# A change to a kernel

A Trainium2 kernel in Tile. Each change is traced through the code before it is run; then its result is given, and at the end why.

## The kernel

This version passes the check below.

~~~python
import math
from contextlib import ExitStack
import numpy as np
import concourse.bass as bass
import concourse.tile as tile
from concourse import mybir
from concourse._compat import with_exitstack
F32 = mybir.dt.float32
F16 = mybir.dt.float16
AF = mybir.ActivationFunctionType
ALU = mybir.AluOpType
AX = mybir.AxisListType
PSUM = bass.MemoryType.PSUM
DRAM = bass.MemoryType.DRAM
H, D, C = 20, 8, 160
S, T, CE = 128, 77, 256
NIP, TT = 4, 73
NG, GH = 7, 3
GW = GH * T
SCALE = 1.0 / math.sqrt(D)
MROW = 96
KST = MROW + H
G = 4
NQ = G * S
TOK = G * T
NSTR = (3,2)
LAG = (10,12)
ACT_K = ()
PSB1 = {"A": 2, "B": 2, "M": 2}
PSB2 = {"A": 3, "B": 2, "M": 3}
def nheads(g):
    return min(GH, H - GH * g)
def tile_off(g, i):
    return 0 if i == 0 else nheads(g) * T - 128
def host_consts():
    kmask = np.zeros((72, GH), np.float32)
    for r in range(72):
        kmask[r, (r % 24) // D] = 1.0
    kind = np.zeros((H, NG, GW), np.float16)
    for h in range(H):
        g, j = divmod(h, GH)
        kind[h, g, j * T:(j + 1) * T] = -1.0
    vmask = np.zeros((128, 2, 2, 24), np.float32)
    vinit = np.zeros((128, NG, 2, 32), np.float32)
    for ty, g in ((0, 0), (1, NG - 1)):
        for i in range(2):
            for p in range(128):
                col = tile_off(g, i) + p
                if i == 1 and col < 128:
                    continue
                j = col // T
                vmask[p, ty, i, j * D:(j + 1) * D] = 1.0
    for g in range(NG):
        ty = 1 if g == NG - 1 else 0
        for i in range(2):
            for j in range(GH):
                jj = j if j < nheads(g) else 0
                vinit[:, g, i, 24 + j] = vmask[:, ty, i, jj * D]
    mv1 = np.zeros((128, H, 86), np.float16)
    mv1[:TT, :, 85] = 1.0
    vipm = np.zeros((80, H), np.float32)
    for n in range(NIP):
        for h in range(H):
            vipm[n * H + h, h] = 1.0
    ident = np.eye(128, dtype=np.float32)
    return {"c_kmask": kmask, "c_kind": kind, "c_vmask": vmask.reshape(128, -1), "c_vinit": vinit.reshape(128, -1),
            "c_mv1": mv1.reshape(128, -1), "c_vipm": vipm, "c_ident": ident, "c_ident16": ident.astype(np.float16)}
@with_exitstack
def xattn_kernel(ctx: ExitStack, tc: tile.TileContext, a: dict, out: bass.AP, layers=(0, 1, 2, 3)):
    nc = tc.nc
    x, ctx_t = a["x"], a["ctx_2048"]
    B = x.shape[0]
    NGRP = B // G
    NBT = min(B, 32)
    NA = B // NBT
    pools = {}
    def pool(name, bufs=1, space=None):
        kw = {"space": space} if space is not None else {}
        return ctx.enter_context(tc.tile_pool(name=name, bufs=bufs, **kw))
    cst = pool("cst")
    dram = pool("dram", 1, DRAM)
    pool_ps = ctx.enter_context(ExitStack())
    psum = pool_ps.enter_context(tc.tile_pool(name="psum0", bufs=2, space=PSUM))
    psb = {"M": 2}
    pro = ctx.enter_context(ExitStack())
    w = pro.enter_context(tc.tile_pool(name="wpro", bufs=2))
    def ps(tag, shape, dt=F32, name="m"):
        return psum.tile(shape, dt, name="ps_" + name, tag=tag, bufs=psb[tag])
    def ct(name, shape, dt=F32):
        return cst.tile(shape, dt, name=name, tag=name)
    ident = ct("ident", [128, 128])
    ident16 = ct("ident16", [128, 128], F16)
    kmask = ct("kmask", [72, GH])
    nc.sync.dma_start(kmask, a["c_kmask"])
    vmask = ct("vmask", [128, 2, 2, 24])
    vipm = ct("vipm", [80, H])
    fmask = ct("fmask", [S, 1])
    nc.sync.dma_start(ident, a["c_ident"])
    nc.sync.dma_start(ident16, a["c_ident16"])
    nc.sync.dma_start(vmask.rearrange("p a b c -> p (a b c)"), a["c_vmask"])
    nc.sync.dma_start(vipm, a["c_vipm"])
    nc.sync.dma_start(fmask, a["fside_S_0"].rearrange("(s o) -> s o", o=1))
    one16 = ct("one16", [128, 16, 1])
    nc.vector.memset(one16, 1.0)
    nc.scalar.preload_act_table_set("natural_log_exp_and_others")
    def load_w(W, transposed):
        kin = W.shape[1] if transposed else W.shape[0]
        nch = (kin + 127) // 128
        dst = w.tile([128, 2, C], F32, name="wld", tag="wld")
        if not transposed:
            for c in range(nch):
                n = min(128, kin - c * 128)
                nc.sync.dma_start(dst[:n, c, :], W[c * 128:c * 128 + n, :])
            return dst
        src = w.tile([128, 2, CE], F32, name="wsrc", tag="wsrc", bufs=1)
        nc.sync.dma_start(src[:, 0, :kin], W[0:128, :])
        nc.sync.dma_start(src[:32, 1, :kin], W[128:160, :])
        for c in range(nch):
            n = min(128, kin - c * 128)
            p_ = ps("M", [128, C])
            nc.tensor.transpose(p_[:n, 0:128], src[:, 0, c * 128:c * 128 + n], ident)
            nc.tensor.transpose(p_[:n, 128:160], src[:32, 1, c * 128:c * 128 + n], ident[:32, :32])
            nc.vector.tensor_copy(dst[:n, c, :], p_[:n])
        return dst
    names = {
        0: ("L0_xattn_to_q_w", "L0_xattn_to_k_w", "L0_xattn_to_v_w", "L0_xattn_to_out_w", "L0_xattn_to_out_b", False),
        1: ("L1_xattn_Wq", "L1_xattn_Wk", "L1_xattn_Wv", "L1_xattn_Wout", "L1_xattn_bout", False),
        2: ("L2_xattn_Wq", "L2_xattn_Wk", "L2_xattn_Wv", "L2_xattn_Wo", "L2_xattn_bo", True),
        3: ("L3_xattn_W_q", "L3_xattn_W_k", "L3_xattn_W_v", "L3_xattn_W_out", "L3_xattn_b_out", False),
    }
    wqh = ct("wqh", [128, 4, NG, 32], F16)
    wql = ct("wql", [128, 4, NG, 32], F16)
    wqr = ct("wqr", [96, 4, NG, 32], F16)
    for t_ in (wqh, wql, wqr):
        nc.gpsimd.memset(t_, 0.0)
    wkh = ct("wkh", [128, 2, 4 * C], F16)
    wkl = ct("wkl", [128, 2, 4 * C], F16)
    wvh = ct("wvh", [128, 2, 4 * C], F16)
    wvl = ct("wvl", [128, 2, 4 * C], F16)
    wo = ct("wo", [128, 3, 2, C])
    nc.gpsimd.memset(wo, 0.0)
    w3 = ct("w3", [128, C])
    w3r = ct("w3r", [128, G, C])
    nc.gpsimd.memset(w3r, 0.0)
    bias3 = ct("bias3", [S, C])
    def padq(t_, l, rows):
        return t_[rows, l, 0:6, 0:24], t_[rows, l, 6, 0:16]
    def gsplit(ap):
        return ap[:, 0:144].rearrange("p (g r) -> p g r", r=24), ap[:, 144:160]
    for l in (3, 0, 1, 2):
        nq, nk, nv, no, nb, tr = names[l]
        dq = load_w(a[nq], tr)
        m0, m1 = gsplit(dq[:, 0, :])
        r0, r1 = gsplit(dq[:32, 1, :])
        for (hi, lo, src_) in ((padq(wqh, l, slice(0, 128)), padq(wql, l, slice(0, 128)), (m0, m1)),):
            for k_ in range(2):
                nc.scalar.copy(hi[k_], src_[k_])
                nc.vector.tensor_tensor(lo[k_], src_[k_], hi[k_], ALU.subtract)
        rh0, rh1 = padq(wqr, l, slice(0, 32)), padq(wqr, l, slice(32, 64))
        rl = padq(wqr, l, slice(64, 96))
        for k_, src_ in enumerate((r0, r1)):
            nc.scalar.copy(rh0[k_], src_)
            nc.scalar.copy(rh1[k_], src_)
            nc.vector.tensor_tensor(rl[k_], src_, rh0[k_], ALU.subtract)
        for nm, hi, lo in ((nk, wkh, wkl), (nv, wvh, wvl)):
            dk = load_w(a[nm], tr)
            sl = slice(l * C, (l + 1) * C)
            nc.scalar.copy(hi[:, :, sl], dk)
            nc.vector.tensor_tensor(lo[:, :, sl], dk, hi[:, :, sl], ALU.subtract)
        if l == 3:
            nc.sync.dma_start(w3, a[no][0:128, :])
            for q_ in range(4):
                nc.sync.dma_start(w3r[32 * q_:32 * q_ + 32, q_, :], a[no][128:160, :])
            nc.sync.dma_start(bias3, a[nb].rearrange("(o c) -> o c", o=1).to_broadcast([S, C]))
        elif not tr:
            for g in range(NG):
                n = nheads(g) * D
                nc.sync.dma_start(wo[32 * (g % 4):32 * (g % 4) + n, l, g // 4, :], a[no][24 * g:24 * g + n, :])
            nc.sync.dma_start(wo[24:25, l, 0, :], a[nb].rearrange("(o c) -> o c", o=1))
        else:
            src = w.tile([128, 2, CE], F32, name="wsrc", tag="wsrc", bufs=1)
            nc.sync.dma_start(src[:, 0, :C], a[no][0:128, :])
            nc.sync.dma_start(src[:32, 1, :C], a[no][128:160, :])
            for g in range(NG):
                n = nheads(g) * D
                p_ = ps("M", [128, C])
                nc.tensor.transpose(p_[:n, 0:128], src[:, 0, 24 * g:24 * g + n], ident)
                nc.tensor.transpose(p_[:n, 128:160], src[:32, 1, 24 * g:24 * g + n], ident[:32, :32])
                nc.vector.tensor_copy(wo[32 * (g % 4):32 * (g % 4) + n, l, g // 4, :], p_[:n])
            nc.sync.dma_start(wo[24:25, l, 0, :], a[nb].rearrange("(o c) -> o c", o=1))
    ipnT = [ct(f"ipnT{i}", [128, 2, NA, 128], F16) for i in range(2)]
    kipd = [dram.tile([C + 8, B, NIP], F16, name=f"kipd{i}", tag=f"kipd{i}") for i in range(2)]
    vipd = dram.tile([NA, NIP, NBT, C], F32, name="vipd", tag="vipd")
    ipT = [w.tile([128, 2, NA, 128], F16, name=f"ipT{i}", bufs=1) for i in range(2)]
    if 3 in layers:
        wkip = load_w(a["L3_xattn_W_k_ip"], False)
        wvip = load_w(a["L3_xattn_W_v_ip"], False)
        wkiph = w.tile([128, 2, C], F16, name="wkiph", bufs=1)
        wkipl = w.tile([128, 2, C], F16, name="wkipl", bufs=1)
        wviph = w.tile([128, 2, C], F16, name="wviph", bufs=1)
        wvipl = w.tile([128, 2, C], F16, name="wvipl", bufs=1)
        for s_, h_, l_ in ((wkip, wkiph, wkipl), (wvip, wviph, wvipl)):
            nc.scalar.copy(h_, s_)
            nc.vector.tensor_tensor(l_, s_, h_, ALU.subtract)
        NT = NIP * NBT
        for i in range(2):
            nc.gpsimd.memset(ipT[i], 0.0)
            nc.gpsimd.memset(ipnT[i], 0.0)
        for ai in range(NA):
            ip = w.tile([128, CE], F32, name="ip", bufs=1)
            for n in range(NIP):
                nc.sync.dma_start(ip[n * NBT:(n + 1) * NBT, :], ctx_t[ai * NBT:(ai + 1) * NBT, TT + n, :])
            sq = w.tile([128, CE], F32, name="ipsq", bufs=1)
            nc.vector.tensor_tensor(sq[:NT], ip[:NT], ip[:NT], ALU.mult)
            ss = w.tile([128, 1], F32, name="ipss", bufs=1)
            nc.vector.tensor_reduce(ss[:NT], sq[:NT], AX.X, ALU.add)
            nc.vector.tensor_scalar(ss[:NT], ss[:NT], 1e-30, None, ALU.max)
            nc.scalar.activation(ss[:NT], ss[:NT], AF.Ln)
            nc.scalar.activation(ss[:NT], ss[:NT], AF.Exp, scale=0.5)
            nc.vector.tensor_scalar(ss[:NT], ss[:NT], 1e-12, None, ALU.max)
            rr = w.tile([128, 1], F32, name="iprr", bufs=1)
            nc.vector.reciprocal(rr[:NT], ss[:NT])
            ipn = w.tile([128, CE], F32, name="ipn", bufs=1)
            nc.vector.tensor_scalar(ipn[:NT], ip[:NT], rr[:NT], None, ALU.mult)
            for src_, dst_ in ((ip, ipT), (ipn, ipnT)):
                h_ = w.tile([128, 2, CE], F16, name="iphl", bufs=1)
                nc.scalar.copy(h_[:NT, 0], src_[:NT])
                nc.vector.tensor_tensor(h_[:NT, 1], src_[:NT], h_[:NT, 0], ALU.subtract)
                for i in range(2):
                    p_ = ps("M", [128, 2, 128], F16)
                    for c in range(2):
                        nc.tensor.transpose(p_[:, c, :NT], h_[:NT, i, c * 128:(c + 1) * 128], ident16[:NT, :NT])
                    nc.vector.tensor_copy(dst_[i][:, :, ai, :NT], p_[:, :, :NT])
        for m0, mn in ((0, 128), (128, 32)):
            p_ = ps("M", [128, NA, 128])
            k_ = 0
            for c in range(2):
                for wt, xt in ((wkiph, ipT[0]), (wkipl, ipT[0]), (wkiph, ipT[1])):
                    nc.tensor.matmul(p_[:mn], wt[:, c, m0:m0 + mn], xt[:, c], start=(k_ == 0), stop=(k_ == 5))
                    k_ += 1
            kh = w.tile([128, NA, NBT, NIP], F16, name="kiph", bufs=1)
            kl = w.tile([128, NA, NBT, NIP], F16, name="kipl", bufs=1)
            for ai in range(NA):
                pv_ = p_[:mn, ai, :NT].rearrange("p (n b) -> p b n", b=NBT)
                nc.scalar.copy(kh[:mn, ai], pv_)
                nc.vector.tensor_tensor(kl[:mn, ai], pv_, kh[:mn, ai], ALU.subtract)
            for i, t_ in enumerate((kh, kl)):
                fl = t_.rearrange("p a b n -> p (a b n)")
                nc.sync.dma_start(kipd[i][m0:m0 + mn].rearrange("r b n -> r (b n)"), fl[:mn])
                if mn == 32:
                    nc.sync.dma_start(kipd[i][C:C + 8].rearrange("r b n -> r (b n)"), fl[0:8])
        for ai in range(NA):
            p_ = ps("M", [128, C])
            k_ = 0
            for c in range(2):
                for wt, xt in ((wviph, ipT[0]), (wvipl, ipT[0]), (wviph, ipT[1])):
                    nc.tensor.matmul(p_, xt[:, c, ai, :], wt[:, c, :], start=(k_ == 0), stop=(k_ == 5))
                    k_ += 1
            vv = w.tile([128, C], F32, name="vipsb", bufs=1)
            nc.vector.tensor_copy(vv[:NT], p_[:NT])
            nc.sync.dma_start(vipd[ai].rearrange("n b c -> (n b) c"), vv[:NT])
    pro.close()
    pool_ps.close()
    kds = [[dram.tile([4 * C + 8, TOK], F16, name=f"kd{i}_{k}", tag=f"kd{i}_{k}") for k in range(2)] for i in range(NGRP)]
    vds = [dram.tile([TOK, 4 * C], F32, name=f"vd{i}", tag=f"vd{i}") for i in range(NGRP)]
    gds = [dram.tile([TT, 2, TOK], F16, name=f"gd{i}", tag=f"gd{i}") for i in range(NGRP)]
    xds = [dram.tile([S, G, C], F32, name=f"xd{i}", tag=f"xd{i}") for i in range(NGRP)]
    def xload(t_, src):
        nc.sync.dma_start(t_, src)
    def do_kv(gi):
        kd, vd = kds[gi], vds[gi]
        b0 = gi * G
        cf = ctx_t[b0:b0 + G].rearrange("b t f -> (b t) f")
        cx = w.tile([128, 3, CE], F32, name="cx", bufs=1)
        nc.sync.dma_start(cx[:, 0:2, :], cf[0:256].rearrange("(k p) f -> p k f", p=128))
        nc.sync.dma_start(cx[:52, 2, :], cf[256:308])
        ch = w.tile([128, 2, 3, CE], F16, name="ch", bufs=1)
        cT = [w.tile([128, 2, TOK], F16, name=f"cT{i}", bufs=1) for i in range(2)]
        for (n, sl) in ((128, slice(0, 2)), (52, slice(2, 3))):
            nc.gpsimd.tensor_copy(ch[:n, 0, sl], cx[:n, sl])
            nc.gpsimd.tensor_tensor(ch[:n, 1, sl], cx[:n, sl], ch[:n, 0, sl], ALU.subtract)
        for i in range(2):
            p_ = ps("M", [128, 2, TOK], F16, name="cT")
            for c in range(2):
                for k_, n in ((0, 128), (1, 128), (2, 52)):
                    nc.tensor.transpose(p_[:, c, k_ * 128:k_ * 128 + n], ch[:n, i, k_, c * 128:(c + 1) * 128], ident16[:n, :n])
            nc.scalar.copy(cT[i], p_)
        yield
        for m in range(5):
            p_ = ps("M", [128, TOK], name="kp")
            k_ = 0
            for c in range(2):
                for wt, xt in ((wkh, cT[0]), (wkl, cT[0]), (wkh, cT[1])):
                    nc.tensor.matmul(p_, wt[:, c, m * 128:(m + 1) * 128], xt[:, c], start=(k_ == 0), stop=(k_ == 5))
                    k_ += 1
            kh = w.tile([128, TOK], F16, name="kh")
            kl = w.tile([128, TOK], F16, name="kl")
            nc.scalar.copy(kh, p_)
            nc.vector.tensor_tensor(kl, p_, kh, ALU.subtract)
            nc.sync.dma_start(kd[0][m * 128:(m + 1) * 128, :], kh)
            nc.sync.dma_start(kd[1][m * 128:(m + 1) * 128, :], kl)
            if m == 4:
                nc.sync.dma_start(kd[0][640:648, :], kh[0:8])
                nc.sync.dma_start(kd[1][640:648, :], kl[0:8])
            yield
        for k_, n in ((0, 128), (1, 128), (2, 52)):
            vs = w.tile([128, 4 * C], F32, name="vs", bufs=1)
            for o0, on in ((0, 480), (480, 160)):
                p_ = ps("M", [128, 480], name="vp")
                i = 0
                for c in range(2):
                    for wt, xt in ((wvh, cT[0]), (wvl, cT[0]), (wvh, cT[1])):
                        nc.tensor.matmul(p_[:n, :on], xt[:, c, k_ * 128:k_ * 128 + n], wt[:, c, o0:o0 + on], start=(i == 0), stop=(i == 5))
                        i += 1
                nc.scalar.copy(vs[:n, o0:o0 + on], p_[:n, :on])
            nc.sync.dma_start(vd[k_ * 128:k_ * 128 + n, :], vs[:n])
            yield
        ai, bb = divmod(b0, NBT)
        p_ = ps("M", [TT, G, T], name="gram")
        for b in range(G):
            for part in range(2):
                k_ = 0
                for c in range(2):
                    for i, j in ((0, 0), (0, 1), (1, 0)):
                        lh = cT[i][:, c, b * T:b * T + TT]
                        if part == 0:
                            nc.tensor.matmul(p_[:, b, 0:TT], lh, cT[j][:, c, b * T:b * T + TT], start=(k_ == 0), stop=(k_ == 5))
                        else:
                            rh = ipnT[j][:, c, ai, :NIP * NBT].rearrange("p (n b) -> p n b", b=NBT)[:, :, bb + b]
                            nc.tensor.matmul(p_[:, b, TT:T], lh, rh, start=(k_ == 0), stop=(k_ == 5))
                        k_ += 1
        gg = w.tile([TT, 2, TOK], F16, name="gg", bufs=1)
        nc.scalar.copy(gg[:, 0], p_.rearrange("p b t -> p (b t)"))
        nc.vector.tensor_tensor(gg[:, 1], p_.rearrange("p b t -> p (b t)"), gg[:, 0], ALU.subtract)
        nc.sync.dma_start(gds[gi], gg)
    def nxt(lst):
        t_ = lst.pop(0)
        lst.append(t_)
        return t_
    def load_kblk(st, gi, l):
        kd, kb = kds[gi], kblks[st]
        nt = T if l < 3 else TT
        kc = w.tile([72, NG, TOK], F16, name="kc", tag="kc", bufs=1)
        for sl_, i in ((0, 0), (1, 1), (2, 0)):
            nc.sync.dma_start(kc[24 * sl_:24 * sl_ + 24], kd[i][l * C:l * C + 168, :].rearrange("(g r) t -> r g t", r=24))
        if l == 3:
            ki = w.tile([72, NG, G, NIP], F16, name="ki", tag=f"ki{st}", bufs=1)
            for sl_, i in ((0, 0), (1, 1), (2, 0)):
                nc.sync.dma_start(ki[24 * sl_:24 * sl_ + 24], kipd[i].rearrange("(g r) b n -> r g b n", r=24)[:, :, gi * G:gi * G + G, :])
        kcv = kc.rearrange("p g (b t) -> p b g t", b=G)
        for j in range(GH):
            ng = NG if j < 2 else NG - 1
            dst, src_, m_ = kb[0:72, :, 0:ng, j * T:j * T + nt], kcv[:, :, 0:ng, 0:nt], kmask[0:72, j:j + 1]
            if j in ACT_K:
                nc.scalar.activation(dst, src_, AF.Copy, scale=m_)
            else:
                nc.vector.tensor_scalar(dst, src_, m_, None, ALU.mult)
            if l == 3:
                nc.vector.tensor_scalar(kb[0:72, :, 0:ng, j * T + TT:(j + 1) * T], ki[:, 0:ng].rearrange("p g b n -> p b g n"), m_, None, ALU.mult)
        return kb
    def load_vblk(st, gi, l):
        vd, vb = vds[gi], vblks[st]
        vdv = vd.rearrange("(b t) c -> t b c", b=G)[:, :, l * C:(l + 1) * C]
        for i in range(2):
            vf = w.tile([128, G, C], F32, name="vf", bufs=2)
            if i == 0:
                nc.sync.dma_start(vf[0:77], vdv[0:77])
                nc.sync.dma_start(vf[77:128], vdv[0:51])
            else:
                nc.sync.dma_start(vf[0:51], vdv[26:77])
                nc.sync.dma_start(vf[51:128], vdv[0:77])
            for b in range(G):
                nc.gpsimd.tensor_tensor(
                    vb[:, b, 0:6, i, 0:24], vf[:, b, 0:144].rearrange("p (g r) -> p g r", r=24),
                    vmask[:, 0:1, i, :].to_broadcast([128, 6, 24]), ALU.mult)
            nc.gpsimd.tensor_tensor(vb[:, :, 6, i, 0:16], vf[:, :, 144:160], vmask[:, 1:2, i, 0:16].to_broadcast([128, G, 16]), ALU.mult)
        return vb
    def do_q(st, xs, l):
        xhl = w.tile([128, G, 352], F16, name="xhl", tag=f"xhl{st}", bufs=1)
        xT = w.tile([128, 3, NQ], F16, name="xT", tag=f"xT{st}", bufs=1)
        pA_ = ps("M", [128, 2, NQ], F16, name="xTa")
        pB_ = ps("M", [96, NQ], F16, name="xTb")
        for b2 in range(0, G, 2):
            bs = slice(b2, b2 + 2)
            nc.scalar.copy(xhl[:, bs, 0:128], xs[:, bs, 0:128])
            nc.scalar.copy(xhl[:, bs, 256:288], xs[:, bs, 128:160])
            nc.gpsimd.tensor_tensor(xhl[:, bs, 128:256], xs[:, bs, 0:128], xhl[:, bs, 0:128], ALU.subtract)
            nc.gpsimd.tensor_tensor(xhl[:, bs, 288:320], xs[:, bs, 128:160], xhl[:, bs, 256:288], ALU.subtract)
            nc.gpsimd.tensor_copy(xhl[:, bs, 320:352], xhl[:, bs, 256:288])
            for b in range(b2, b2 + 2):
                for i in range(2):
                    nc.tensor.transpose(pA_[:, i, b * S:(b + 1) * S], xhl[:, b, i * 128:(i + 1) * 128], ident16)
                nc.tensor.transpose(pB_[:, b * S:(b + 1) * S], xhl[:, b, 256:352], ident16)
        nc.scalar.copy(xT[:, 0:2], pA_)
        nc.vector.tensor_copy(xT[0:96, 2], pB_)
        yield
        qs = qss[st]
        qhl = w.tile([128, 2, 2, NQ], F16, name="qhl", tag=f"qhl{st}", bufs=1)
        for hf in range(2):
            gs = range(4 * hf, min(NG, 4 * hf + 4))
            n = 32 * len(gs)
            pq = ps("M", [128, NQ], name="q")
            for k_, (wt, rows, sl_) in enumerate(((wqh, 128, 0), (wql, 128, 0), (wqh, 128, 1), (wqr, 96, 2))):
                for g in gs:
                    c0 = 32 * (g % 4)
                    nc.tensor.matmul(pq[c0:c0 + 32, :], wt[:rows, l, g, :], xT[:rows, sl_, :], start=(k_ == 0), stop=(k_ == 3))
            nc.scalar.copy(qhl[:n, 0, hf], pq[:n])
            nc.vector.tensor_tensor(qhl[:n, 1, hf], pq[:n], qhl[:n, 0, hf], ALU.subtract)
        for gb in range(4):
            nh = 2 if gb < 3 else 1
            for slot, t_ in ((0, 0), (1, 0), (2, 1)):
                if nh == 2:
                    nc.sync.dma_start(qs[24 * slot:24 * slot + 24, gb:gb + 5:4, :], qhl[32 * gb:32 * gb + 24, t_, :, :])
                else:
                    nc.sync.dma_start(qs[24 * slot:24 * slot + 24, gb, :], qhl[32 * gb:32 * gb + 24, t_, 0, :])
        yield
    def do_max(st, qs, kb, l, ipS=None):
        nt = T if l < 3 else TT
        for b2 in range(0, G, 2):
            m16 = w.tile([128, 2, H], F16, name="m16", tag=f"m16{st}", bufs=2)
            for b in range(b2, b2 + 2):
                for i in range(4):
                    gs = range(2 * i, min(NG, 2 * i + 2))
                    nh = sum(nheads(g) for g in gs)
                    pa = ps("A", [128, 2 * GW], name="A")
                    for k_, g in enumerate(gs):
                        wd = nheads(g) * T
                        nc.tensor.matmul(pa[:, k_ * GW:k_ * GW + wd], qs[0:96, g, b * S:(b + 1) * S], kb[0:96, b, g, 0:wd], start=True, stop=True)
                    v = pa[:, 0:nh * T].rearrange("p (h t) -> p h t", t=T)
                    nc.vector.tensor_reduce(m16[:, b - b2, 6 * i:6 * i + nh], v[:, :, 0:nt], AX.X, ALU.max)
                    if ipS is not None:
                        nc.scalar.copy(ipS[:, b, 6 * i:6 * i + nh, :], v[:, :, TT:T])
                if b % 2 == 0:
                    yield
            pm = ps("M", [H, 2, S], F16, name="mT")
            for k_ in range(2):
                nc.tensor.transpose(pm[:, k_, :], m16[:, k_, :], ident16)
            mT = w.tile([H, 2 * S], F16, name="mT", tag=f"mT{st}", bufs=2)
            nc.scalar.copy(mT, pm.rearrange("p b s -> p (b s)"))
            nc.sync.dma_start(qs[MROW:KST, :, b2 * S:(b2 + 2) * S], mT[:, None, :].to_broadcast([H, NG, 2 * S]))
            yield
    def do_layer(st, gi, l, xs, xn):
        kb = load_kblk(st, gi, l)
        vb = load_vblk(st, gi, l)
        yield
        yield from do_q(st, xs, l)
        qs = qss[st]
        yield from do_max(st, qs, kb, l)
        pv = None
        for b in range(G):
            if b % 2 == 0:
                pv = nxt(pvs)
                at = w.tile([128, 2, 2, S], F32, name="at", tag=f"at{st}", bufs=1)
            for hf in range(2):
                gs = list(range(4 * hf, min(NG, 4 * hf + 4)))
                for i in range(2):
                    pb = ps("B", [128, 4, S], name="B")
                    for k_, g in enumerate(gs):
                        o = tile_off(g, i)
                        nc.tensor.matmul(pb[:, k_, :], kb[0:KST, b, g, o:o + 128], qs[0:KST, g, b * S:(b + 1) * S], start=True, stop=True)
                    P = w.tile([128, 4, S], F32, name="P", tag=f"P{st}", bufs=2)
                    nc.scalar.activation(P[:, 0:len(gs)], pb[:, 0:len(gs)], AF.Exp, scale=SCALE)
                    for k_, g in enumerate(gs):
                        c0 = 32 * (g % 4)
                        nc.tensor.matmul(pv[c0:c0 + 27, b % 2, hf, :], vb[:, b, g, i, 0:27], P[:, k_, :], start=(i == 0), stop=(i == 1))
            yield
            if b % 2 == 1:
                t1 = w.tile([128, 512], F32, name="t1", tag=f"t1{st}", bufs=1)
                nc.vector.transpose(t1, pv.rearrange("p b h s -> p (b h s)"))
                rd = w.tile([128, 16, 3], F32, name="rd", tag=f"rd{st}", bufs=2)
                tv = t1.rearrange("p (k r) -> p k r", r=32)
                nc.vector.reciprocal(rd, tv[:, :, 24:27])
                tn_ = tv[:, :, 0:24].rearrange("p k (j d) -> p k j d", d=D)
                nc.gpsimd.tensor_tensor(tn_, tn_, rd[:, :, :, None].to_broadcast([128, 16, 3, D]), ALU.mult)
                nc.vector.tensor_copy(tv[:, :, 24:25], one16)
                nc.vector.transpose(at.rearrange("p b h s -> p (b h s)"), t1)
                po = ps("M", [128, 2, C], name="out")
                for k_ in range(2):
                    nc.tensor.matmul(po[:, k_, :], at[:, k_, 0, :], wo[:, l, 0, :], start=True, stop=False)
                    nc.tensor.matmul(po[:, k_, :], at[0:96, k_, 1, :], wo[0:96, l, 1, :], start=False, stop=True)
                nc.vector.tensor_tensor(xn[:, b - 1:b + 1], po, xs[:, b - 1:b + 1], ALU.add)
                yield
    def do_layer3(st, gi, xs):
        b0 = gi * G
        ai, bb = divmod(b0, NBT)
        kb = load_kblk(st, gi, 3)
        vd = vds[gi]
        v3 = w.tile([TT, G, C], F32, name="v3", tag=f"v3{st}", bufs=1)
        nc.sync.dma_start(v3, vd.rearrange("(b t) c -> t b c", b=G)[0:TT, :, 3 * C:4 * C])
        vip = w.tile([80, G, C], F32, name="vip", tag=f"vip{st}", bufs=1)
        gg = w.tile([TT, 2, TOK], F16, name="gg", tag=f"gg{st}", bufs=1)
        nc.sync.dma_start(gg, gds[gi])
        gh, gl = (gg[:, i].rearrange("p (b t) -> p b t", b=G) for i in range(2))
        for n in range(NIP):
            srcd = vipd[ai, n, bb:bb + G, :]
            nc.sync.dma_start(vip[n * H:(n + 1) * H], srcd[None].to_broadcast([H, G, C]))
        for b in range(G):
            vv = vip[:, b].rearrange("p (h d) -> p h d", d=D)
            nc.gpsimd.tensor_tensor(vv, vv, vipm[:, :, None].to_broadcast([80, H, D]), ALU.mult)
        ipS = w.tile([128, G, H, NIP], F32, name="ipS", tag=f"ipS{st}", bufs=1)
        yield
        yield from do_q(st, xs, 3)
        qs = qss[st]
        yield from do_max(st, qs, kb, 3, ipS)
        sm = w.tile([128, G, H, 13], F32, name="sm", tag=f"sm{st}", bufs=1)
        nsq = w.tile([128, G, H], F32, name="nsq", tag=f"nsq{st}", bufs=1)
        for b in range(G):
            nc.gpsimd.tensor_tensor(xs[:, b], xs[:, b], bias3, ALU.add)
        for b in range(G):
            mh, ml = nxt(mvs)
            nc.vector.tensor_copy(mh[0:TT, :, 0:T], gh[:, b:b + 1, :].to_broadcast([TT, H, T]))
            nc.vector.tensor_copy(ml[0:TT, :, 0:T], gl[:, b:b + 1, :].to_broadcast([TT, H, T]))
            vv = v3[:, b].rearrange("p (h d) -> p h d", d=D)
            nc.gpsimd.tensor_copy(mh[0:TT, :, 77:85], vv)
            nc.gpsimd.tensor_tensor(ml[0:TT, :, 77:85], vv, mh[0:TT, :, 77:85], ALU.subtract)
            ph, pl = nxt(phl)
            PA = w.tile([128, H, TT], F32, name="PA", bufs=2)
            for i in range(4):
                gs = range(2 * i, min(NG, 2 * i + 2))
                nh = sum(nheads(g) for g in gs)
                pa = ps("A", [128, 2 * GW], name="A2")
                for k_, g in enumerate(gs):
                    wd = nheads(g) * T
                    nc.tensor.matmul(pa[:, k_ * GW:k_ * GW + wd], qs[0:KST, g, b * S:(b + 1) * S], kb[0:KST, b, g, 0:wd], start=True, stop=True)
                v = pa[:, 0:nh * T].rearrange("p (h t) -> p h t", t=T)
                nc.scalar.activation(PA[:, 6 * i:6 * i + nh, :], v[:, :, 0:TT], AF.Exp, scale=SCALE)
            yield
            for i in range(5):
                pb = ps("B", [TT, 4, S], name="B3")
                for k_ in range(4):
                    g, j = divmod(4 * i + k_, GH)
                    nc.tensor.matmul(pb[:, k_, :], kb[0:KST, b, g, j * T:j * T + TT], qs[0:KST, g, b * S:(b + 1) * S], start=True, stop=True)
                P = w.tile([TT, 4, S], F32, name="P3", bufs=2)
                nc.scalar.activation(P, pb, AF.Exp, scale=SCALE)
                hsl = slice(4 * i, 4 * i + 4)
                nc.scalar.copy(ph[0:TT, hsl], P)
                nc.gpsimd.tensor_tensor(pl[0:TT, hsl], P, ph[0:TT, hsl], ALU.subtract)
            yield
            for i in range(4):
                pk = ps("A", [128, 5, 86], name="K")
                for k_ in range(5):
                    h = 5 * i + k_
                    nc.tensor.matmul(pk[:, k_, :], ph[:, h, :], mh[:, h, :], start=True, stop=False)
                    nc.tensor.matmul(pk[:, k_, :], ph[:, h, :], ml[:, h, :], start=False, stop=False)
                    nc.tensor.matmul(pk[:, k_, :], pl[:, h, :], mh[:, h, :], start=False, stop=True)
                hsl = slice(5 * i, 5 * i + 5)
                tmp = w.tile([128, TT], F16, name="tmp", bufs=2)
                for k_ in range(5):
                    h = 5 * i + k_
                    nc.vector.scalar_tensor_tensor(tmp, pk[:, k_, 0:TT], 1.0, PA[:, h, :], ALU.mult, ALU.mult, accum_out=nsq[:, b, h:h + 1])
                nc.scalar.copy(sm[:, b, hsl, :], pk[:, :, TT:86])
            yield
        den = sm[:, :, :, 12]
        nrm = w.tile([128, G, H], F32, name="nrm", tag=f"nrm{st}", bufs=1)
        nc.vector.tensor_scalar(nsq, nsq, 1e-30, None, ALU.max)
        nc.scalar.activation(nrm, nsq, AF.Ln)
        nc.scalar.activation(nrm, nrm, AF.Exp, scale=0.5)
        nc.vector.scalar_tensor_tensor(nrm, den, 1e-12, nrm, ALU.mult, ALU.max)
        r2 = w.tile([128, G, H], F32, name="r2", tag=f"r2{st}", bufs=1)
        nc.vector.reciprocal(r2, nrm)
        u = w.tile([128, G, NIP, H], F32, name="u", tag=f"u{st}", bufs=1)
        mx = w.tile([128, G, H], F32, name="mx", tag=f"mx{st}", bufs=1)
        for b in range(G):
            nc.vector.tensor_tensor(u[:, b].rearrange("p n h -> p h n"), sm[:, b, :, 0:4], r2[:, b, :, None].to_broadcast([128, H, NIP]), ALU.mult)
            nc.vector.scalar_tensor_tensor(u[:, b].rearrange("p n h -> p h n"), ipS[:, b], 2.0 * SCALE, u[:, b].rearrange("p n h -> p h n"), ALU.mult, ALU.add)
            nc.vector.tensor_reduce(mx[:, b], u[:, b].rearrange("p n h -> p h n"), AX.X, ALU.max)
            nc.vector.tensor_tensor(u[:, b], u[:, b], mx[:, b:b + 1, :].to_broadcast([128, NIP, H]), ALU.subtract)
        nc.scalar.activation(u, u, AF.Exp, scale=0.5)
        sm2 = w.tile([128, G, H], F32, name="sm2", tag=f"sm2{st}", bufs=1)
        for b in range(G):
            nc.vector.tensor_reduce(sm2[:, b], u[:, b].rearrange("p n h -> p h n"), AX.X, ALU.add)
        rs = w.tile([128, G, H], F32, name="rs", tag=f"rs{st}", bufs=1)
        nc.vector.reciprocal(rs, sm2)
        nc.vector.tensor_scalar(rs, rs, fmask, None, ALU.mult)
        rdn = w.tile([128, G, H], F32, name="rdn", tag=f"rdn{st}", bufs=1)
        nc.vector.reciprocal(rdn, den)
        tn = w.tile([128, G, H, D], F32, name="tn", tag=f"tn{st}", bufs=1)
        for b in range(G):
            nc.vector.tensor_tensor(u[:, b], u[:, b], rs[:, b:b + 1, :].to_broadcast([128, NIP, H]), ALU.mult)
            nc.vector.tensor_tensor(tn[:, b], sm[:, b, :, 4:12], rdn[:, b, :, None].to_broadcast([128, H, D]), ALU.mult)
        yield
        pp = ps("M", [80, G, S], name="pT")
        for b in range(G):
            nc.tensor.transpose(pp[:, b, :], u[:, b].rearrange("p n h -> p (n h)"), ident)
        pT = w.tile([80, G, S], F32, name="pT", tag=f"pT{st}", bufs=1)
        nc.scalar.copy(pT, pp)
        t0 = ps("M", [128, G, S], name="t0")
        t1 = ps("M", [128, S], name="t1")
        for b in range(G):
            tb = tn[:, b].rearrange("p h d -> p (h d)")
            nc.tensor.matmul(t0[:, b, :], tb[:, 0:128], ident, start=True, stop=False)
            nc.tensor.matmul(t0[:, b, :], vip[:, b, 0:128], pT[:, b, :], start=False, stop=True)
        for b in range(G):
            tb = tn[:, b].rearrange("p h d -> p (h d)")
            nc.tensor.matmul(t1[32 * b:32 * b + 32, :], tb[:, 128:160], ident, start=True, stop=False)
        for b in range(G):
            nc.tensor.matmul(t1[32 * b:32 * b + 32, :], vip[:, b, 128:160], pT[:, b, :], start=False, stop=True)
        at0 = w.tile([128, G, S], F32, name="at0", tag=f"at0{st}", bufs=1)
        at1 = w.tile([128, S], F32, name="at1", tag=f"at1{st}", bufs=1)
        nc.scalar.copy(at0, t0)
        nc.vector.tensor_copy(at1, t1)
        yield
        for b2 in range(0, G, 2):
            po = ps("M", [128, 2, C], name="out")
            for k_ in range(2):
                b = b2 + k_
                nc.tensor.matmul(po[:, k_, :], at0[:, b, :], w3, start=True, stop=False)
                nc.tensor.matmul(po[:, k_, :], at1, w3r[:, b, :], start=False, stop=True)
            nc.vector.tensor_tensor(xs[:, b2:b2 + 2], po, xs[:, b2:b2 + 2], ALU.add)
        nc.sync.dma_start(out[gi * G:(gi + 1) * G].rearrange("b s c -> s b c"), xs)
        yield
    def run(gens, lag):
        live = list(gens)
        step = 0
        while any(s_ is not None for s_ in live):
            for st, s_ in enumerate(live):
                if s_ is None or step < lag * st:
                    continue
                try:
                    next(s_)
                except StopIteration:
                    live[st] = None
            step += 1
    def const_tiles(n, with_v):
        for i in range(n):
            kb = w.tile([128, G, NG, GW], F16, name=f"kb{i}", bufs=1)
            for b in range(G):
                (nc.gpsimd if b % 2 else nc.vector).memset(kb[:, b], 0.0)
                nc.sync.dma_start(kb[MROW:KST, b], a["c_kind"])
            kblks.append(kb)
            q_ = w.tile([128, NG, NQ], F16, name=f"qs{i}", bufs=1)
            nc.gpsimd.memset(q_, 0.0)
            qss.append(q_)
            if with_v:
                vb = w.tile([128, G, NG, 2, 32], F32, name=f"vb{i}", bufs=1)
                for b in range(G):
                    nc.sync.dma_start(vb[:, b].rearrange("p a b c -> p (a b c)"), a["c_vinit"])
                vblks.append(vb)
    kblks, vblks, qss, pvs = [], [], [], []
    with ExitStack() as p1:
        w = p1.enter_context(tc.tile_pool(name="w1", bufs=2))
        psum = p1.enter_context(tc.tile_pool(name="psum1", bufs=2, space=PSUM))
        psb = PSB1
        NS = min(NSTR[0], NGRP)
        const_tiles(NS, True)
        for i in range(2):
            p_ = psum.tile([128, 2, 2, S], F32, name=f"pv{i}", bufs=1)
            nc.vector.memset(p_, 1.0)
            pvs.append(p_)
        def stream1(st):
            for gi in range(st, NGRP, NS):
                yield from do_kv(gi)
                xs = w.tile([128, G, C], F32, name="xs", tag=f"xs{st}", bufs=2)
                nc.sync.dma_start(xs, x[gi * G:(gi + 1) * G].rearrange("b s c -> s b c"))
                for l in layers:
                    if l < 3:
                        xn = w.tile([128, G, C], F32, name="xs", tag=f"xs{st}", bufs=2)
                        yield from do_layer(st, gi, l, xs, xn)
                        xs = xn
                if 3 in layers:
                    nc.sync.dma_start(xds[gi], xs)
                else:
                    nc.sync.dma_start(out[gi * G:(gi + 1) * G].rearrange("b s c -> s b c"), xs)
        run([stream1(st) for st in range(NS)], LAG[0])
    kblks, qss, mvs, phl = [], [], [], []
    with ExitStack() as p2:
        w = p2.enter_context(tc.tile_pool(name="w2", bufs=2))
        psum = p2.enter_context(tc.tile_pool(name="psum2", bufs=2, space=PSUM))
        psb = PSB2
        NS2 = min(NSTR[1], NGRP) if 3 in layers else 0
        const_tiles(NS2, False)
        for i in range(2):
            ph = w.tile([128, H, S], F16, name=f"ph{i}", bufs=1)
            pl = w.tile([128, H, S], F16, name=f"pl{i}", bufs=1)
            nc.gpsimd.memset(ph, 0.0)
            nc.gpsimd.memset(pl, 0.0)
            phl.append((ph, pl))
            mh = w.tile([128, H, 86], F16, name=f"mh{i}", bufs=1)
            ml = w.tile([128, H, 86], F16, name=f"ml{i}", bufs=1)
            nc.sync.dma_start(mh.rearrange("p a b -> p (a b)"), a["c_mv1"])
            nc.gpsimd.memset(ml, 0.0)
            mvs.append((mh, ml))
        def stream2(st):
            for gi in range(st, NGRP, NS2):
                xs = w.tile([128, G, C], F32, name="xs", tag=f"xs{st}", bufs=2)
                nc.sync.dma_start(xs, xds[gi])
                yield from do_layer3(st, gi, xs)
        run([stream2(st) for st in range(NS2)], LAG[1])
_INS = ["x", "ctx_2048", "fside_S_0",
        "L0_xattn_to_q_w", "L0_xattn_to_k_w", "L0_xattn_to_v_w", "L0_xattn_to_out_w", "L0_xattn_to_out_b",
        "L1_xattn_Wq", "L1_xattn_Wk", "L1_xattn_Wv", "L1_xattn_Wout", "L1_xattn_bout",
        "L2_xattn_Wq", "L2_xattn_Wk", "L2_xattn_Wv", "L2_xattn_Wo", "L2_xattn_bo",
        "L3_xattn_W_q", "L3_xattn_W_k", "L3_xattn_W_v", "L3_xattn_W_k_ip", "L3_xattn_W_v_ip", "L3_xattn_W_out", "L3_xattn_b_out"]
def kernel(**inputs):
    import concourse.bacc as _bacc
    from concourse.bass_utils import run_bass_kernel_spmd as _run
    nc = _bacc.Bacc("TRN2", target_bir_lowering=False, num_devices=1)
    arrays, args = {}, {}
    feed = {n: np.ascontiguousarray(inputs[n]) for n in _INS}
    feed.update(host_consts())
    for name, v in feed.items():
        arrays[f"in_{name}"] = v
        args[name] = nc.dram_tensor(f"in_{name}", v.shape, mybir.dt.from_np(v.dtype), kind="ExternalInput").ap()
    o = nc.dram_tensor("out_0", tuple(feed["x"].shape), F32, kind="ExternalOutput").ap()
    with tile.TileContext(nc) as tc:
        xattn_kernel(tc, args, o)
    r = _run(nc, [arrays], core_ids=[0])
    return r.results[0]["out_0"]
~~~

## The check

Each version is built for the chip and then run in the instruction-level simulator with its race detector on. The run must end, and the outputs must be finite and agree with the reference within bounds. A version can fail by a data race, a semaphore race, a deadlock, NaN or inf, wrong values, a read of memory that it has not written, or a refusal by the build. The simulator fills memory that was never written with NaN and refuses most reads of bytes that still belong to an earlier tile. Tile gives a tile its slot at its first write; tiles of one tag take their slots in the order in which the code first writes them, while other ready work may be reordered; a deadlock over slots is found when the kernel is built.

## Change 1, to the kernel above

~~~diff
--- before.py
+++ after.py
@@ -24,7 +24,7 @@
 NQ = G * S
 TOK = G * T
 NSTR = (3,2)
-LAG = (10,12)
+LAG = (4,4)
 ACT_K = ()
 PSB1 = {"A": 2, "B": 2, "M": 2}
 PSB2 = {"A": 3, "B": 2, "M": 3}
~~~

### Trace

1. The diff has one hunk. `LAG = (10,12)` becomes `LAG = (4,4)`. `LAG[0]` sets the start offset of the three `stream1` generators, and `LAG[1]` that of the two `stream2` generators. No shape, operand or instruction changes. Only the order in which the streams emit code changes. That touches whatever the streams share: `pvs`, `mvs`, `phl`, the tags without `{st}` (`cx`, `ch`, `cT0`, `cT1`, `kc`, `vf`, `kh`, `kl`, `vs`, `gg`, `PA`, `P3`, `tmp`), and PSUM tags A, B and M.

2. Step counts for phase 1. `do_kv` yields 1 time after `cT`, 5 times in the m loop and 3 times in the V loop, so 9 times. The gram part runs in resume 9, together with layer 0's loads. A layer yields 1 (load) + 2 (`do_q`) + 4 (`do_max`) + 6 = 13 times. A group is 9 + 39 = 48 resumes. `step < lag * st` makes stream 1 run its resume 0 at step 4 and stream 2 at step 8; formerly these were steps 10 and 20.

3. Question: can three streams collide on the two `pvs` tiles? A `pv` is taken at layer offset 7 or 10 and read by `nc.vector.transpose(t1, pv...)` two resumes later. Stream 0 takes at 16, 19, 29, 32, 42, 45; stream 1 at 20, 23, 33, 36, 46, 49; stream 2 at 24, 27, 37, 40, 50, 53. Merged: 16, 19, 20, 23, 24, 27, 29, 32, 33, 36 and so on. Each second successor lies at least 4 steps later, while a hold lasts through start + 2. For instance the take at 16 is read at 18 and reused at 20. Closed by `pv = nxt(pvs)` with these numbers.

4. Question: do `mvs`, `phl` and `PA` (`bufs=2`) collide in phase 2? `do_layer3` yields 1 + 2 + 4 + 12 + 3 = 22 times, with holds starting at 7, 10, 13, 16 and lasting three resumes. Stream 1 starts at 11, 14, 17, 20. Merged: 7, 10, 11, 13, 14, 16, 17, 20. Each second successor is at least 3 later: 10 is finished at 12 before 13, and 11 at 13 before 14. Two streams never hold more than two sets. This closes.

5. Question: which shared tiles live across yields in `do_kv`? `cx` and `ch` are last read in resume 0. `kh`, `kl`, `vs` and `gg` are written and drained within one resume. `cT = [w.tile([128, 2, TOK], F16, name=f"cT{i}", bufs=1) ...]` is written in resume 0 by `nc.scalar.copy(cT[i], p_)`. It is read by the K matmuls (resumes 1 to 5), the V matmuls (6 to 8) and the gram (`lh = cT[i][:, c, ...]`, resume 9). Each `cT` has one slot and no `{st}` in its name. With the old lag of 10, stream 1's resume 0 came after stream 0's step 9, so the last reader was already in the code.

6. With lag 4, at step 4 stream 0 emits the K matmul of m = 3, then stream 1 emits its resume 0. Its copy into `cT0` needs the slot that stream 0 keeps until the gram of step 9. Could reordering let stream 0's later work run ahead, since it does not read stream 1's data? That work needs PSUM tag M: `p_ = ps("M", [128, TOK], name="kp")` for m = 4 at step 5, then the `vp` tiles and `gram`.

7. The M tag has two slots in phase 1: `"M": 2` in `PSB1`. Stream 1's resume 0 writes two M tiles by transposes, one for i = 0 and one for i = 1. Their inputs, `ch` and `ident16`, do not wait on `cT`, so both can be written. Each M tile is released only after `nc.scalar.copy(cT[i], p_)`. Both copies wait for the `cT0` and `cT1` slots.

8. First writes of one tag go in code order, so stream 0's `kp` for m = 4 comes after those two M tiles and finds both slots held. The cycle is: stream 1's copies wait for stream 0's gram to finish with `cT`; stream 0's m = 4 `kp`, `vp` and gram wait for an M slot; both M slots wait for stream 1's copies. Reordering cannot break it, because an M tile later in code may not be first written ahead of the earlier ones. Queue order on ScalarE adds nothing needed here.

9. Does the cycle need a second stream? `NS = min(NSTR[0], NGRP)`; B is not printed, but any B of at least 8 gives two streams. The prologue's `NBT = min(B, 32)` and `NA` suggest a large batch.

10. Weighing: the `pvs`, `mvs` and `PA` rotations stay sound, so no wrong values arise from them. The `cT`/M cycle is certain on every schedule and sits in the first group of phase 1. The forecast is a slot deadlock, found when the kernel is built.

Verdict before the run: it deadlocks (chance of passing: 3 in 100).

### Result

The version deadlocked.

~~~text
DeadlockException: Deadlock detected!
Tile cT0_647 (needed by I-660, InstTensorCopy from kernel.py::287) is waiting for a slot of tag 'cT0' (without tag= or offset=, a tile's tag is its name) of pool 'w1' (bufs=1); all of that tag's slots are held by cT0_569.
Tile ps_kp_669 (needed by I-670, InstMatmult from kernel.py::294) is waiting for a slot of tag 'M' of pool 'psum1' (bufs=2); all of that tag's slots are held by ps_cT_653, ps_cT_661.
Tile cT1_648 (needed by I-668, InstTensorCopy from kernel.py::287) is waiting for a slot of tag 'cT1' (without tag= or offset=, a tile's tag is its name) of pool 'w1' (bufs=1); all of that tag's slots are held by cT1_570.
Tile cx_4393 (needed by I-4394, InstDMACopy from kernel.py::275) is waiting for a slot of tag 'cx' (without tag= or offset=, a tile's tag is its name) of pool 'w1' (bufs=1); all of that tag's slots are held by cx_4089.
Tile ch_4092 (needed by I-4095, InstTensorCopy from kernel.py::280) is waiting for a slot of tag 'ch' (without tag= or offset=, a tile's tag is its name) of pool 'w1' (bufs=1); all of that tag's slots are held by ch_793.
If the tiles on a line above must be live at the same time, raise bufs= for their tag or give some of them another tag.
  line 705, in kernel: with tile.TileContext(nc) as tc:
~~~

## Trying a fix

Steps 6 to 8 found it: I-660 and I-668 wait for `cT0_569` and `cT1_570`, while `ps_kp_669` waits for `ps_cT_653` and `ps_cT_661`. `do_kv` must finish with `cT` within lag 4; dropping the m loop's `yield` does that without added SBUF.

~~~diff
--- before.py
+++ after.py
@@ -303,5 +303,4 @@
                 nc.sync.dma_start(kd[0][640:648, :], kh[0:8])
                 nc.sync.dma_start(kd[1][640:648, :], kl[0:8])
-            yield
         for k_, n in ((0, 128), (1, 128), (2, 52)):
             vs = w.tile([128, 4 * C], F32, name="vs", bufs=1)
~~~

`do_kv` now yields 4 times, so stream 0 emits its gram in step 4 just before stream 1's resume 0; stream 2 follows stream 1 likewise at step 8. A group becomes 43 resumes for every stream, so later groups keep the offset. Takes from `pvs` fall at 11, 14, 15, 18, 19, 22, 24, each after the earlier read. Space is unchanged. The remaining risk is a hidden fault in phase 2, whose rotations recount as sound. Chance of passing: 91 in 100.

The patched version passed the check.

The run confirms that a change of the emission order alone removes the cycle: both values of `LAG = (4,4)` stay, and both phases pass, though not on a chip. The patch cures the fault for the check without another slot. It gives up the five interleaving points that followed the K blocks. The margin is nil: stream 0's gram and stream 1's resume 0 share a step, so a further `yield` before the gram in `do_kv` or a smaller `LAG[0]` would bring the overlap back.

## Why change 1 failed

The rule that decides the case is stated with the check: tiles of one tag are first written in code order. A stream that still needs an M slot therefore cannot pass another stream whose M tiles come earlier in the code, even when the slots of those tiles can be freed only after it has gone on.

The starting kernel was protected by lag 10 against the nine yields of `do_kv`: stream 1's resume 0 came one step after the last reader of `cT`.

On a chip. The build stops while the instructions are being ordered, so no program exists and nothing reaches a chip.

The trace in hindsight. Steps 5 to 8 decided it, and they hold. Step 1 goes too far where it says that no operand changes: `nxt(pvs)` hands out the two tiles in the order of the calls. With three streams, the first take of stream 0's second layer is the fourth take at the old lag and the seventh at the new one, so it gets the other tile. The deadlock does not depend on this.

Step 9 rested on the unprinted B. The message makes its answer likely: the waits for `ch_4092` and `cx_4393` look like those of later groups, so that more than two groups exist and all three streams run.

Steps 3 and 4 closed their suspicions by count before any lag-4 order could run. The patched version runs phase 2 with the spacing of step 4 and passes. In phase 1 its takes of `pvs` come five resumes earlier in the first group than step 3 lists, with the same distances between streams; that order passes too.

To carry over. When a change alters the lag between interleaved generators, or the yields within them, compare the lag with the resume span of the tiles of each tag they share and with that tag's slot count. Then check whether the blocked writer already holds slots, in PSUM or SBUF, that the current holder still needs.
